# A change to a kernel

A Trainium2 kernel in raw Bass. Each change is traced through the code before it is run; then its result is given, and at the end why.

## The inputs

From the reference program:

~~~python
kernel_name = 'mk_xattn_ffn_d2_seqx_r8_9f516b'
~~~

The reference program's inputs, by name, type and shape:

~~~text
x: float32 [128, 64, 128]
ctx_1024: float32 [128, 64, 128]
L0_ffn_w1: float32 [512, 128]
L0_ffn_conv_w: float32 [512, 1, 3]
L0_ffn_conv_b: float32 [512]
L0_ffn_w2: float32 [128, 512]
L1_ffn_w1: float32 [512, 128]
L1_ffn_w2: float32 [128, 512]
~~~

## The kernel

This version passes the check below. Parts that the changes do not touch are left out, as marked.

~~~python
import concourse.bass as bass
from concourse import mybir
from contextlib import ExitStack
import numpy as np
F32 = mybir.dt.float32
F16 = mybir.dt.float16
ALU = mybir.AluOpType
ACT = mybir.ActivationFunctionType
AX = mybir.AxisListType
P = 128
NB, SEQ, D = 128, 64, 128
HID = 512
HEADS, HD = 16, 8
TILES = NB * SEQ // P
G = 4
NG = TILES // G
SPG = G * P // SEQ
CH = HID // P
SLOT = 32
VW = 2 * (2 * HD + 1)
AVN = 96
EPS = 1e-5
MAGIC = 1.5 * 2 ** 23
HALF_MAGIC = 1.5 * 2 ** 10
C_CREDIT = 1
HBANK = (1, 2, 6, 7)
BACK_LAG = {"B": 3, "D": 3}
LEAD = 2
CBUF = 4
# ... lines 30 to 43 stand in the diff
    es = ExitStack()
    def sb(name, shape, dt=F32):
        return es.enter_context(nc.sbuf_tensor(name, shape, dt))
    def sem(name):
        return es.enter_context(nc.semaphore(name))
    xg = x.rearrange("b s d -> (b s) d").rearrange("(t p) d -> p t d", p=P)
    cg = ctx_.rearrange("b s d -> (b s) d").rearrange("(t p) d -> p t d", p=P)
    og = out.rearrange("b s d -> (b s) d").rearrange("(t p) d -> p t d", p=P)
    with es:
        X = sb("X", [P, TILES, D])
        tables = sb("tables", [P, 5, D])
        cosq, sinq, cosk, sink, ident = (tables[:, n, :] for n in range(5))
        pad16 = sb("pad16", [P, 2 * HEADS * SLOT + D], F16)
        qpad, kpad = pad16[:, 0:HEADS * SLOT], pad16[:, HEADS * SLOT:2 * HEADS * SLOT]
        ident16 = pad16[:, 2 * HEADS * SLOT:]
        wall = sb("wall", [P, 4, HID])
        tern = sb("tern", [P, 4, HID], F16)
        wsum = sb("wsum", [P, 4])
        wscale = sb("wscale", [P, 4])
        wrec = sb("wrec", [P, 4])
        ones = sb("ones", [P, P])
        ones33 = sb("ones33", [33, P], F16)
        cw = sb("cw", [P, CH, 3])
        cwhl = sb("cwhl", [P, 2, CH, 3])
        cwh16 = sb("cwh16", [P, CH, 3], F16)
        cb = sb("cb", [1, HID])
        cbs = sb("cbs", [1, HID])
        cbl = sb("cbl", [1, HID], F16)
        bias33 = sb("bias33", [33, HID], F16)
        wk = sb("wk", [P, 2, 3, CH, D], F16)
        convT = sb("convT", [P, 2, 3, HID], F16)
        wT = sb("wT", [P, 3, HID], F16)
# ... lines 76 to 82 left out
        spare2 = sb("spare2", [P, 1])
        mhalf = sb("mhalf", [P, G])
        n = sb("n", [P, 2, G, D])
        ctxb = sb("ctxb", [P, CBUF, G, D])
# ... lines 87 to 95 left out
        vT = sb("vT", [P, 2, 3, 2, SPG, SEQ], F16)
# ... lines 97 to 105 left out
        rb = sb("rb", [P, G, D])
        qr = sb("qr", [P, G, D])
        kr = sb("kr", [P, G, D])
        qp = sb("qp", [P, 2, G, HEADS, SLOT], F16)
        kp = sb("kp", [P, 2, G, HEADS, SLOT], F16)
        vx = sb("vx", [P, 2, G, HEADS // 2 * VW + AVN - VW])
        qT4 = sb("qT4", [P, 2, 4, P], F16)
        kbd = sb("kbd", [P, G, 4, 2, 4, SEQ], F16)
        q2T = sb("q2T", [P, 2, 4, P], F16)
        pT = sb("pT", [P, 2, 2 * HID])
        nm = sb("nm", [P, 2, HEADS])
        rden = sb("rden", [P, HEADS // 2, 2])
        O = sb("O", [P, 2, G, D])
# ... lines 119 to 129 stand in the diff
        rstd_ready = {s: sem(f"rstd_ready_{s}") for s in stages}
        n_ready = {s: sem(f"n_ready_{s}") for s in stages}
# ... lines 132 to 141 stand in the diff
        f = {}
        for s in "BD":
            f[s] = {k: sem(f"{k}_{s}") for k in
                    ("q_chain", "v_hi", "front", "front_tr", "front_T", "hid", "hid_act", "h_chain", "h_scale", "h_q",
# ... lines 146 to 152 stand in the diff
        c_rden, c_o, c_mh, c_vx = sem("c_rden"), sem("c_o"), sem("c_mh"), sem("c_vx")
        block = es.enter_context(nc.Block())
        def xs(i):
            return X[:, bass.ds(i * G, G), :]
        def xt_(i, t):
            return X[:, bass.ds(i * G + t, 1), :].rearrange("p a d -> p (a d)")
        def nth(i, c):
            return (i - c) // CBUF + 1
        def later(i, t, d):
# ... lines 162 to 190 stand in the diff
                sp.dma_start(og[:, bass.ds(i * G, G), :], xs(i)).then_inc(out_sem, 16)
            sp.wait_ge(out_sem, 16 * NG)
        @block.vector
# ... lines 194 to 252 stand in the diff
                v.wait_ge(ln_chain[s], 2 * i + 1)
                V.tensor_copy(spare[:, :], stats[:, 0, 0:1])
                for t in range(G):
                    o = V.bn_aggr(mv[:, t, :], stats[:, t, :])
                o.then_inc(ln_chain[s], 1)
                v.wait_ge(ln_chain[s], 2 * i + 2)
                V.tensor_scalar(nmean[:, :], mv[:, :, 0], -1.0, None, ALU.mult)
                V.tensor_scalar(veps[:, :], mv[:, :, 1], EPS, None, ALU.add).then_inc(var_ready[s], 1)
            def a_evac(i):
                v.wait_ge(a_ntr, i + 1)
                wait(v, a_x1, i)
                V.tensor_copy(nT[:, :, :], ps[:, 0, :].rearrange("p (t q) -> p t q", t=G)).then_inc(a_nT, 1)
            def a_body(i, c):
                if there(i + 2):
                    ln_stats("A", i + 2)
                if there(i - 1):
                    v.wait_ge(a_o, i)
                    V.tensor_tensor(xs(i - 1), xs(i - 1), ps[:, 3, :].rearrange("p (t d) -> p t d", t=G), ALU.add).then_inc(x_done["A"], 1)
                if there(i):
                    v.wait_ge(a_g, i + 1)
                    for b in range(2):
                        r = slice(SEQ * b, SEQ * (b + 1))
                        o = V.tensor_tensor(hbd[r, :, SEQ * b:SEQ * (b + 1)], ps[r, 2, 0:G * SEQ].rearrange("p (t q) -> p t q", t=G),
                                            g1[r, :, :], ALU.mult)
# ... lines 277 to 284 stand in the diff
                m1 = 0 if s == "B" else 2
                qc = 5 if s == "B" else 3
                def in_abs(i, p):
                    v.wait_ge(n_ready[s], i + 1)
                    V.tensor_reduce(nabs[:, :], n[:, p, :, :], AX.X, ALU.max, apply_absolute_value=True).then_inc(w["q_chain"], 1)
                def scale_in(i, p):
                    v.wait_ge(w["q_chain"], qc * i + 1)
                    V.tensor_scalar(nabs[:, :], nabs[:, :], 1e-5, 1.0 / 127.0, ALU.max, ALU.mult).then_inc(w["q_chain"], 1)
                    v.wait_ge(w["q_chain"], qc * i + 2)
                    V.reciprocal(qs[:, :], nabs[:, :]).then_inc(w["q_chain"], 1)
                    if s == "D":
                        V.tensor_scalar(rsc[:, p, :], nabs[:, :], wscale[:, m1:m1 + 1], None, ALU.mult).then_inc(w["in_scale"], 1)
# ... lines 297 to 310 left out
                def hid_max(i, t):
                    T = 4 * i + t
                    v.wait_ge(w["hid_act"], T + 1)
                    V.tensor_reduce(habs[:, t:t + 1], h[:, t, :], AX.X, ALU.max, apply_absolute_value=True).then_inc(w["h_chain"], 1)
                def hid_scale(i, t):
                    T = 4 * i + t
                    v.wait_ge(w["h_chain"], 2 * T + 1)
                    V.tensor_scalar(hinv[:, t:t + 1], habs[:, t:t + 1], 1e-5, 1.0 / 127.0, ALU.max, ALU.mult).then_inc(w["h_chain"], 1)
                    v.wait_ge(w["h_chain"], 2 * T + 2)
                    V.reciprocal(hs[:, t:t + 1], hinv[:, t:t + 1]).then_inc(w["h_scale"], 1)
                def add_out(i, p):
# ... lines 322 to 325 left out
                    o.then_inc(x_done[s], 1)
                def body(i, c):
                    p = c % 2
                    if there(i - 2):
                        add_out(i - 2, p)
                    if there(i + 1):
                        in_abs(i + 1, 1 - p)
                        scale_in(i + 1, 1 - p)
                        quant_in(i + 1, 1 - p)
                    if there(i):
                        hid_max(i, 0)
                        hid_scale(i, 0)
                    if there(i):
                        hid_max(i, 1)
                        hid_scale(i, 1)
                    if there(i + 2):
                        ln_stats(s, i + 2)
                    if there(i):
                        hid_max(i, 2)
                        hid_scale(i, 2)
# ... lines 346 to 358 stand in the diff
                    for g_ in range(3):
                        rows = slice(SLOT * g_, SLOT * (g_ + 1))
                        o = V.tensor_copy(kbd[rows, u, :, :, g_, :].rearrange("p r b j -> p (r b) j"),
                                          bank16(4)[rows, 0:HID].rearrange("p (u j) -> p u j", j=SEQ))
                    o.then_inc(c_kT, 1)
                def maxima(T, p, t):
                    v.wait_ge(c_s1, T + 1)
                    V.tensor_reduce(nm[:, t % 2, :], ps[:, 0:2, :].rearrange("p a (u j) -> p (a u) j", j=SEQ),
                                    AX.X, ALU.max, negate=True).then_inc(c_max, 1)
                    v.wait_ge(c_max, T + 1)
                    V.tensor_copy(qp[:, p, t, :, 28], nm[:, t % 2, :]).then_inc(c_mh, 1)
                    v.wait_ge(c_mh, T + 1)
                    V.tensor_tensor(qp[:, p, t, :, 29], nm[:, t % 2, :], qp[:, p, t, :, 28], ALU.subtract).then_inc(c_m, 1)
                def normalise(T, p, t, i):
                    v.wait_ge(c_av, T + 1)
                    av = ps[:, 6, 0:HEADS // 2 * VW].rearrange("p (h b w) -> p h b w", h=HEADS // 2, b=2)
                    V.reciprocal(rden[:, :, :], av[:, :, :, 2 * HD]).then_inc(c_rden, 1)
                    if t == 0:
                        wait(v, x_done["C"], C_CREDIT + (i - 1))
                    v.wait_ge(c_rden, T + 1)
                    for b in range(2):
                        for hp in range(2):
                            src = slice(SEQ * hp, SEQ * (hp + 1))
                            o = V.tensor_tensor(
                                O[SEQ * b:SEQ * (b + 1), p, t, :].rearrange("p (h w d) -> p h w d", w=2, d=HD)[:, :, hp, :],
                                av[src, :, b, HD * hp:HD * (hp + 1)],
                                rden[src, :, b:b + 1].broadcast_to([SEQ, HEADS // 2, HD]), ALU.mult)
                    o.then_inc(c_o, 1)
                def body(i, c):
                    p = c % 2
                    for t in range(G):
                        T = G * i + t
                        if there(i - 1):
                            normalise(T - 4, 1 - p, t, i - 1)
                        g1_, t1 = later(i, t, 1)
                        if there(g1_):
                            evac_k(T + 1, t1)
                        if t == 0 and there(i + 2):
# ... lines 397 to 408 stand in the diff
            def power(s, i):
                g.wait_ge(var_ready[s], i + 1)
                POOL.tensor_tensor(rstd[:, :], veps[:, :], mhalf[:, :], ALU.pow).then_inc(rstd_ready[s], 1)
                g.wait_ge(rstd_ready[s], 2 * i + 1)
                POOL.tensor_tensor(nbias[:, :], nmean[:, :], rstd[:, :], ALU.mult).then_inc(rstd_ready[s], 1)
            def a_body(i, c):
                if there(i + 2):
                    power("A", i + 2)
            def ffn(s):
                w = f[s]
                lag = BACK_LAG[s]
                m2 = 1 if s == "B" else 3
                def low(i):
                    g.wait_ge(w["v_hi"], i + 1)
                    POOL.tensor_tensor(vhl[:, 1, :, :], vq[:, :, :], vhl[:, 0, :, :], ALU.subtract).then_inc(w["front"], 1)
                def quant_in(i, p):
                    g.wait_ge(w["in_scale"], i + 1)
                    wait(g, w["front_tr"], i)
                    POOL.tensor_tensor(spare2[:, :], qs[:, 0:1], qs[:, 0:1], ALU.mult)
                    for t in range(G):
                        o = POOL.tensor_scalar(vhl[:, 0, t, :], n[:, p, t, :], qs[:, t:t + 1], HALF_MAGIC, ALU.mult, ALU.add)
                    o.then_inc(w["front"], 1)
                def quant(i, t, p):
                    T = 4 * i + t
                    g.wait_ge(w["h_scale"], T + 1)
                    wait(g, w["h_tr"], T - 3)
                    POOL.tensor_tensor(hr[:, G * p + t:G * p + t + 1], hinv[:, t:t + 1], wscale[:, m2:m2 + 1], ALU.mult)
                    POOL.tensor_scalar(hq[:, t, :], h[:, t, :], hs[:, t:t + 1], HALF_MAGIC, ALU.mult, ALU.add).then_inc(w["h_q"], 1)
                def body(i, c):
                    p = c % 2
                    if there(i + 1):
                        if s == "B":
                            low(i + 1)
                        else:
                            quant_in(i + 1, 1 - p)
                    if there(i):
                        quant(i, 0, p)
                    if there(i):
                        quant(i, 1, p)
                    if there(i + 2):
                        power(s, i + 2)
# ... lines 450 to 456 stand in the diff
                        return a.unsqueeze(1).broadcast_to([P, G, D])
                    POOL.tensor_tensor(ra[:, :, :], src, table(cos), ALU.mult)
                    for w in range(2):
                        for t in range(G):
                            s_ = src[:, t, :].rearrange("p (h w d) -> p h w d", w=2, d=HD // 2)[:, :, 1 - w, :]
                            t_ = sin.rearrange("p (h w d) -> p h w d", w=2, d=HD // 2)[:, :, w, :]
                            d_ = rb[:, t, :].rearrange("p (h w d) -> p h w d", w=2, d=HD // 2)[:, :, w, :]
                            o = POOL.tensor_tensor(d_, s_, t_, ALU.mult)
                    o.then_inc(c_rope, 1)
                def rope_q(i, p):
                    g.wait_ge(n_ready["C"], i + 1)
                    rope(i, n[:, p, :, :], cosq, sinq)
                    g.wait_ge(c_rope, 2 * i + 2)
                    wait(g, c_lo, 2 * i)
                    POOL.tensor_tensor(qr[:, :, :], ra[:, :, :], rb[:, :, :], ALU.add).then_inc(c_qr, 1)
                    g.wait_ge(c_qr, i + 1)
                def rope_k(i, c):
                    g.wait_ge(c_ctx[c], 16 * nth(i, c))
                    rope(i, ctxb[:, c, :, :], cosk, sink)
                    g.wait_ge(c_rope, 2 * i + 1)
                    wait(g, c_lo, 2 * i - 1)
                    POOL.tensor_tensor(kr[:, :, :], ra[:, :, :], rb[:, :, :], ALU.add).then_inc(c_kr, 1)
                    g.wait_ge(c_kr, i + 1)
                g.sem_inc(x_done["C"], C_CREDIT)
                def add(i, p):
                    g.wait_ge(c_o, 4 * i + 4)
                    POOL.tensor_tensor(xs(i), xs(i), O[:, p, :, :], ALU.add).then_inc(x_done["C"], 1)
                def low_k(i, p):
                    g.wait_ge(c_hik, i + 1)
                    POOL.tensor_tensor(kp[:, p, :, :, 16:24].rearrange("p t h d -> p (t h) d"), kr[:, :, :].rearrange("p t (h d) -> p (t h) d", d=HD),
                                       kp[:, p, :, :, 0:8].rearrange("p t h d -> p (t h) d"), ALU.subtract).then_inc(c_lo, 1)
                def low_q(i, p):
                    g.wait_ge(c_hiq, i + 1)
                    POOL.tensor_tensor(qp[:, p, :, :, 8:16].rearrange("p t h d -> p (t h) d"), qr[:, :, :].rearrange("p t (h d) -> p (t h) d", d=HD),
                                       qp[:, p, :, :, 0:8].rearrange("p t h d -> p (t h) d"), ALU.subtract).then_inc(c_lo, 1)
                def body(i, c):
                    p = c % 2
                    if there(i + 1):
                        low_k(i + 1, 1 - p)
                    if there(i + 2):
                        power("C", i + 2)
                        rope_k(i + 2, (c + 2) % CBUF)
                    if there(i + 1):
                        low_q(i + 1, 1 - p)
                    if there(i + 2):
# ... lines 502 to 518 stand in the diff
                    o = S.activation(n[:, p, t, :], xt_(i, t), ACT.Identity, bias=nbias[:, t:t + 1], scale=rstd[:, t:t + 1])
                o.then_inc(n_ready[s], 1)
            def a_body(i, c):
                p = c % 2
                if there(i):
                    a.wait_ge(a_x1, i + 1)
                    wait(a, a_h, i)
                    S.activation(g1[:, :, :], ps[:, 2, 0:G * SEQ].rearrange("p (t q) -> p t q", t=G), ACT.Gelu_apprx_tanh).then_inc(a_g, 1)
                if there(i + 1):
                    a.wait_ge(a_ctr, i + 2)
                    S.copy(cT[:, :, :], ps[:, 1, :].rearrange("p (t q) -> p t q", t=G)).then_inc(a_cT, 1)
# ... lines 530 to 532 left out
            def ffn(s):
                w = f[s]
                lag = BACK_LAG[s]
                taps = 3 if s == "B" else 1
                def front(i, p, tap):
                    a.wait_ge(w["front_tr"], i + 1)
                    if s == "B":
                        src = bank16(0).rearrange("p (b q) -> p b q", q=SEQ)
                        dst = vT[:, p, tap, :, :, :].rearrange("p a b q -> p (a b) q")
                        o = S.copy(dst[:, :, max(1 - tap, 0):SEQ + min(1 - tap, 0)],
                                   src[:, :, max(tap - 1, 0):SEQ + min(tap - 1, 0)])
                    else:
                        o = S.activation(qT[:, p, :, :], bank16(0)[:, 0:HID].rearrange("p (t q) -> p t q", t=G), ACT.Copy, bias=-HALF_MAGIC)
                    o.then_inc(w["front_T"], 1)
                def act(i, t, p):
                    T = 4 * i + t
                    a.wait_ge(w["hid"], T + 1)
                    wait(a, w["h_q"], T - 3)
                    if s == "B":
                        S.activation(h[:, t, :], ps[:, HBANK[t], :], ACT.Silu, scale=wscale[:, 0:1]).then_inc(w["hid_act"], 1)
                    else:
                        S.activation(h[:, t, :], ps[:, HBANK[t], :], ACT.Gelu, scale=rsc[:, p, t:t + 1]).then_inc(w["hid_act"], 1)
                def back(T, k):
                    a.wait_ge(w["h_tr"], T + 1)
                    S.activation(hqT[:, k, :, :], bank16(3)[:, k * HID:(k + 1) * HID].rearrange("p (c q) -> p c q", c=CH), ACT.Copy, bias=-HALF_MAGIC).then_inc(w["h_T"], 1)
                def body(i, c):
                    p = c % 2
                    for t in range(G):
                        T = G * i + t
                        if t == 3 and there(i + 1):
                            for tap in range(min(taps, 2)):
                                front(i + 1, 1 - p, tap)
                        if there(i):
                            act(i, t, p)
                        if t == 3 and there(i + 1) and s == "B":
                            front(i + 1, 1 - p, 2)
                        if there(later(i, t, -lag)[0]):
# ... lines 570 to 576 stand in the diff
                    wait(a, c_q2tr, 4 * (i - 1))
                    q3 = qr[:, :, :].rearrange("p t (h d) -> p (t h) d", d=HD)
                    qd = qp[:, p, :, :, :].rearrange("p t h s -> p (t h) s")
                    S.copy(qd[:, :, 0:8], q3)
                    S.copy(qd[:, :, 16:24], q3).then_inc(c_hiq, 1)
                def high_k(i, p):
                    a.wait_ge(c_kr, i + 1)
                    wait(a, c_ktr, 4 * (i - 1))
                    k3 = kr[:, :, :].rearrange("p t (h d) -> p (t h) d", d=HD)
                    kd = kp[:, p, :, :, :].rearrange("p t h s -> p (t h) s")
                    S.copy(kd[:, :, 0:8], k3)
                    S.copy(kd[:, :, 8:16], k3).then_inc(c_hik, 1)
                def values(i, p, c, b):
# ... lines 590 to 598 left out
                    if b == 1:
                        o.then_inc(c_vx, 1)
                def evac_k(T, u):
                    a.wait_ge(c_ktr, T + 1)
                    wait(a, c_s2, T - 3)
                    S.copy(kbd[3 * SLOT:, u, :, :, 3, :].rearrange("p r b j -> p (r b) j"),
                           bank16(4)[3 * SLOT:, 0:HID].rearrange("p (u j) -> p u j", j=SEQ)).then_inc(c_kTa, 1)
                def evac_q(T, k):
                    a.wait_ge(c_qtr, T + 1)
                    wait(a, c_s1, T - 1)
                    S.copy(qT4[:, k, :, :].rearrange("p r q -> p (r q)"), bank16(7)[:, 0:HID]).then_inc(c_qT, 1)
                def evac_q2(T, k):
                    a.wait_ge(c_q2tr, T + 1)
                    wait(a, c_s2, T - 1)
                    S.copy(q2T[:, k, :, :].rearrange("p r q -> p (r q)"), bank16(5)[:, 0:HID]).then_inc(c_q2T, 1)
                def exps(T, k):
# ... lines 615 to 621 stand in the diff
                        T = G * i + t
                        g1_, t1 = later(i, t, 1)
                        if there(g1_):
                            evac_k(T + 1, t1)
                            evac_q(T + 1, t1 % 2)
                        if there(later(i, t, -1)[0]):
                            evac_q2(T - 1, (t - 1) % 2)
                        if there(later(i, t, -2)[0]):
                            exps(T - 2, t % 2)
                        if there(i + 1):
                            if t == 0:
                                high_k(i + 1, 1 - p)
                            if t == 1:
                                high_q(i + 1, 1 - p)
                            if t >= 2:
# ... lines 637 to 669 stand in the diff
                    t_.wait_ge(a_h, i)
                    wait(t_, x_done["A"], i - 1)
                    for t in range(G):
                        o = T_.matmul(ps[:, 3, t * D:(t + 1) * D], hbd[:, t, :], ctxb[:, (c - 1) % CBUF, t, :], start=True, stop=True)
                    o.then_inc(a_o, 1)
                if there(i):
                    t_.wait_ge(a_nT, i + 1)
                    t_.wait_ge(a_cT, i + 1)
                    for t in range(G):
                        for b in range(2):
                            r = slice(SEQ * b, SEQ * (b + 1))
                            o = T_.matmul(ps[r, 2, t * SEQ:(t + 1) * SEQ], cT[:, t, r], nT[:, t, r], start=True, stop=True)
                    o.then_inc(a_x1, 1)
                if there(i + 1):
                    t_.wait_ge(a_ctx[(c + 1) % CBUF], 16 * nth(i + 1, (c + 1) % CBUF))
# ... lines 685 to 687 left out
                    t_.wait_ge(n_ready["A"], i + 2)
# ... lines 689 to 691 left out
            def ffn(s):
# ... lines 693 to 703 left out
                def hidden(i, t, p):
# ... lines 705 to 707 left out
                    if s == "B":
# ... lines 709 to 716 left out
                        T_.matmul(hid, ones33[:, :], bias33[:, :], start=False, stop=True).then_inc(w["hid"], 1)
                    else:
                        if t == 0:
                            t_.wait_ge(w["front_T"], i + 1)
                        T_.matmul(hid, qT[:, p, t, :], wT[:, 1, :], start=True, stop=True).then_inc(w["hid"], 1)
# ... lines 722 to 728 left out
                def mm2(T, t, i, p):
                    k = t % 2
                    t_.wait_ge(w["h_T"], T + 1)
                    if t == 0:
                        wait(t_, x_done[s], i - 1)
# ... lines 734 to 738 left out
                def body(i, c):
                    p = c % 2
                    for t in range(G):
                        T = G * i + t
                        if there(i):
                            hidden(i, t, p)
                        g3, t3 = later(i, t, -lag - 1)
                        if there(g3):
                            mm2(T - lag - 1, t3, g3, p if t > lag else 1 - p)
                        g2, t2 = later(i, t, -lag)
                        if there(g2):
# ... lines 750 to 756 stand in the diff
                        o = T_.transpose(bank16(bank)[:, r * P:(r + 1) * P], src[:, p, t, 4 * r:4 * r + 4, :].rearrange("p h s -> p (h s)"), ident16)
                    o.then_inc(done, 1)
                def tr_kq(T, p, t, i):
                    if t == 0:
                        t_.wait_ge(c_lo, 2 * i + 2)
                    wait(t_, c_kT, T)
                    wait(t_, c_kTa, T)
                    tr(kp, 4, p, t, c_ktr)
                    wait(t_, c_qT, T)
                    tr(qp, 7, p, t, c_qtr)
# ... lines 767 to 781 left out
                def s2(T, k, t):
                    t_.wait_ge(c_q2T, T + 1)
                    wait(t_, c_exp, T)
                    for r in range(4):
                        for b in range(2):
                            c = slice(SEQ * b, SEQ * (b + 1))
                            for h_ in range(4):
                                at = ((r % 2) * 4 + h_) * SEQ
# ... lines 790 to 799 left out
                def body(i, c):
                    p = c % 2
                    for t in range(G):
                        T = G * i + t
                        if there(i):
                            s1(T, t % 2, t)
                        g1_, t1 = later(i, t, 1)
                        if there(g1_):
                            tr_kq(T + 1, p if t1 else 1 - p, t1, g1_)
                        gm, tm = later(i, t, -1)
                        if there(gm):
                            tr_q2(T - 1, p if t else 1 - p, tm)
                        gm, tm = later(i, t, -2)
                        if there(gm):
                            s2(T - 2, t % 2, tm)
                        gm, tm = later(i, t, -3)
                        if there(gm):
# ... lines 817 to 831 stand in the diff
    fr = np.outer(np.arange(SEQ, dtype=f4), inv).astype(f4)
    emb = np.concatenate([fr, fr], -1)
    sign = np.concatenate([-np.ones(HD // 2, f4), np.ones(HD // 2, f4)])
    cos = np.tile(np.cos(emb), (2, HEADS)).astype(f4)
    sin = np.tile(np.sin(emb) * sign, (2, HEADS)).astype(f4)
    sc = f4(1.0 / np.sqrt(f4(HD)))
    tab = np.concatenate([cos * sc, sin * sc, cos, sin, np.eye(P, dtype=f4)], 1).astype(f4)
    slope = np.array([2.0 ** (-8.0 * i / HEADS) for i in range(1, HEADS + 1)], f4)
    pos = (np.arange(P) % SEQ).astype(f4)
    b = (pos[:, None] * slope[None, :]).astype(f4)
    hi = b.astype(f2)
    lo = (b - hi.astype(f4)).astype(f2)
# ... lines 844 to 849 left out
    pads = np.concatenate([q.reshape(P, -1), k.reshape(P, -1), np.eye(P, dtype=f2)], 1)
    return tab, pads
_INS = ["x", "ctx_1024", "L0_ffn_w1", "L0_ffn_conv_w", "L0_ffn_conv_b", "L0_ffn_w2", "L1_ffn_w1", "L1_ffn_w2"]
def kernel(**inputs):
# ... lines 854 to 856 left out
    tab, pads = constants()
# ... lines 858 to 864 left out
~~~

## The check

Each version is built for the chip and then run in the instruction-level simulator with its race detector on. The run must end, and the outputs must be finite and agree with the reference within bounds. A version can fail by a data race, a semaphore race, a deadlock, NaN or inf, wrong values, a read of memory that it has not written, or a refusal by the build. The simulator fills memory that was never written with NaN and refuses most reads of bytes that still belong to an earlier tile.

## Change 1, to the kernel above

~~~diff
--- before.py
+++ after.py
@@ -30,14 +30,32 @@
 def wait(eng, sem, count):
     if not (isinstance(count, int) and count <= 0):
         eng.wait_ge(sem, count)
-def over_groups(eng, body):
-    for i in range(-LEAD, LEAD):
-        body(i, i % CBUF)
-    with eng.Fori(0, (NG - 2 * LEAD) // CBUF) as j:
-        for u in range(LEAD, LEAD + CBUF):
-            body(CBUF * j + u, u % CBUF)
-    for i in range(NG - LEAD, NG + LEAD):
-        body(i, i % CBUF)
+def run_stages(eng, bodies, between, extra):
+    names = list(bodies)
+    if names[0] != "A":
+        for i in sorted(extra):
+            extra[i]()
+    def one(s, i):
+        bodies[s](i, i % CBUF)
+        if s == "A" and i in extra:
+            extra[i]()
+    for k, s in enumerate(names):
+        if k == 0:
+            one(s, -2)
+            one(s, -1)
+        for i in range(LEAD):
+            one(s, i)
+        with eng.Fori(0, (NG - 2 * LEAD) // CBUF) as j:
+            for u in range(LEAD, LEAD + CBUF):
+                bodies[s](CBUF * j + u, u % CBUF)
+        for i in range(NG - LEAD, NG):
+            one(s, i)
+        for i in range(LEAD):
+            if k + 1 < len(names):
+                bodies[names[k + 1]](i - LEAD, (i - LEAD) % CBUF)
+            one(s, NG + i)
+        if k + 1 < len(names):
+            between(names[k + 1])
 def there(i):
     return not isinstance(i, int) or 0 <= i < NG
 def program(nc, x, ctx_, w1a, conv_w, conv_b, w2a, w1b, w2b, tab, pads, out, stages="ABCD"):
@@ -119,11 +137,11 @@
         ps = es.enter_context(nc.psum_tensor("ps", [P, 8, 512], F32))
         def bank16(b):
             return ps[:, b, :].bitcast(F16)
-        x_in, tab_in, pad_in, w_in = sem("x_in"), sem("tab_in"), sem("pad_in"), sem("w_in")
+        x_in = [sem(f"x_in{k}") for k in range(3)]
+        tab_in, pad_in, w_in, slots_in, zeros = sem("tab_in"), sem("pad_in"), sem("w_in"), sem("slots_in"), sem("zeros")
         bias_in, sets = sem("bias_in"), sem("sets")
         w_abs, w_tot, w_dve, w_ready = sem("w_abs"), sem("w_tot"), sem("w_dve"), sem("w_ready")
         w_tr, w_ev = sem("w_tr"), sem("w_ev")
-        weights_done = sem("weights_done")
         out_sem = sem("out_sem")
         ln_chain = {s: sem(f"ln_chain_{s}") for s in stages}
         var_ready = {s: sem(f"var_ready_{s}") for s in stages}
@@ -132,10 +150,7 @@
         x_done = {s: sem(f"x_done_{s}") for s in stages}
         before = {s: stages[k - 1] if k else None for k, s in enumerate(stages)}
         def stage_start(eng, s):
-            if before[s]:
-                eng.wait_ge(x_done[before[s]], NG + (C_CREDIT if before[s] == "C" else 0))
-            else:
-                eng.wait_ge(weights_done, 1)
+            eng.wait_ge(x_done[before[s]], NG + (C_CREDIT if before[s] == "C" else 0))
         a_ctx = [sem(f"a_ctx{c}") for c in range(CBUF)]
         a_ntr, a_ctr, a_nT, a_cT = sem("a_ntr"), sem("a_ctr"), sem("a_nT"), sem("a_cT")
         a_x1, a_g, a_h, a_o = sem("a_x1"), sem("a_g"), sem("a_h"), sem("a_o")
@@ -146,7 +161,7 @@
                      "h_tr", "h_T", "o_done", "in_scale")}
         c_ctx = [sem(f"c_ctx{c}") for c in range(CBUF)]
         c_rope, c_qr, c_kr = sem("c_rope"), sem("c_qr"), sem("c_kr")
-        c_hiq, c_hik, c_lo, c_pads = sem("c_hiq"), sem("c_hik"), sem("c_lo"), sem("c_pads")
+        c_hiq, c_hik, c_lo = sem("c_hiq"), sem("c_hik"), sem("c_lo")
         c_qtr, c_ktr, c_qT, c_kT, c_kTa = sem("c_qtr"), sem("c_ktr"), sem("c_qT"), sem("c_kT"), sem("c_kTa")
         c_s1, c_max, c_m = sem("c_s1"), sem("c_max"), sem("c_m")
         c_q2tr, c_q2T, c_s2, c_exp, c_av = sem("c_q2tr"), sem("c_q2T"), sem("c_s2"), sem("c_exp"), sem("c_av")
@@ -162,29 +177,40 @@
             return i + (t + d) // G, (t + d) % G
         @block.sync
         def _(sp):
-            sp.dma_start(wall[:, 0, :].rearrange("p (c d) -> p c d", c=CH), w1a.rearrange("(c p) d -> p c d", p=P)).then_inc(w_in, 16)
-            sp.dma_start(wall[:, 1, :], w2a).then_inc(w_in, 16)
-            sp.dma_start(wall[:, 2, :].rearrange("p (c d) -> p c d", c=CH), w1b.rearrange("(c p) d -> p c d", p=P)).then_inc(w_in, 16)
-            sp.dma_start(wall[:, 3, :], w2b).then_inc(w_in, 16)
-            sp.dma_start(cw[:, :, :], conv_w.rearrange("(c p) o k -> p c (o k)", p=P)).then_inc(w_in, 16)
-            sp.dma_start(cb[:, :], conv_b.rearrange("(a n) -> a n", a=1)).then_inc(w_in, 16)
-            sp.dma_start(tables[:, :, :], tab.rearrange("p (n d) -> p n d", n=5)).then_inc(tab_in, 16)
-            sp.dma_start(pad16[:, :], pads).then_inc(pad_in, 16)
-            sp.dma_start(X[:, :, :], xg).then_inc(x_in, 16)
-            sp.wait_ge(w_ready, 1)
-            sp.dma_start(bias33[32:33, :], cbl[:, :]).then_inc(bias_in, 16)
-            def ctx_loads(s, arrived, used):
-                stage_start(sp, s)
-                for i in range(CBUF):
-                    sp.dma_start(ctxb[:, i, :, :], cg[:, i * G:(i + 1) * G, :]).then_inc(arrived[i], 16)
+            def x_load(k, lo, hi):
+                sp.dma_start(X[:, lo * G:hi * G, :], xg[:, lo * G:hi * G, :]).then_inc(x_in[k], 16)
+            def ctx_load(i, arrived):
+                sp.dma_start(ctxb[:, i, :, :], cg[:, i * G:(i + 1) * G, :]).then_inc(arrived[i], 16)
+            def ctx_ring(arrived, used):
                 with sp.Fori(0, NG // CBUF - 1) as j:
                     for c in range(CBUF):
                         sp.wait_ge(used, CBUF * j + (c + 1))
                         sp.dma_start(ctxb[:, c, :, :], cg[:, bass.ds(j * (CBUF * G) + (CBUF + c) * G, G), :]).then_inc(arrived[c], 16)
+            x_load(0, 0, 2)
+            sp.dma_start(tables[:, :, :], tab.rearrange("p (n d) -> p n d", n=5)).then_inc(tab_in, 16)
             if "A" in stages:
-                ctx_loads("A", a_ctx, a_o)
+                ctx_load(0, a_ctx)
+                ctx_load(1, a_ctx)
+            x_load(1, 2, 3)
+            if "A" in stages:
+                ctx_load(2, a_ctx)
+                ctx_load(3, a_ctx)
+            x_load(2, 3, NG)
+            sp.dma_start(pad16[:, :], pads).then_inc(pad_in, 16)
+            for buf, at in ((qp, 0), (kp, HEADS * SLOT)):
+                for p in range(2):
+                    for t in range(G):
+                        sp.dma_start(buf[:, p, t, :, :].rearrange("p h s -> p (h s)"), pads[:, at:at + HEADS * SLOT]).then_inc(slots_in, 16)
+            if "A" in stages:
+                ctx_ring(a_ctx, a_o)
+            sp.wait_ge(w_ready, 1)
+            sp.dma_start(bias33[32:33, :], cbl[:, :]).then_inc(bias_in, 16)
             if "C" in stages:
-                ctx_loads("C", c_ctx, c_vx)
+                if "A" in stages:
+                    sp.wait_ge(a_o, NG)
+                for i in range(CBUF):
+                    ctx_load(i, c_ctx)
+                ctx_ring(c_ctx, c_vx)
             last = stages[-1]
             with sp.Fori(0, NG) as i:
                 sp.wait_ge(x_done[last], i + 1 + (C_CREDIT if last == "C" else 0))
@@ -194,59 +220,49 @@
         def _(v):
             V = nc.vector
             V.memset(ones[:, :], 1.0)
-            V.memset(mhalf[:, :], -0.5)
             V.memset(hbd[:, :, :], 0.0)
             V.memset(ones33[:, :], 1.0)
-            V.memset(bias33[:, :], 0.0)
-            V.memset(vT[:, :, :, :, :, :], 0.0)
-            V.memset(kbd[:, :, :, :, :, :], 0.0)
-            V.memset(vx[:, :, :, :], 0.0).then_inc(sets, 1)
-            v.wait_ge(sets, 1)
-            for b in range(2):
-                V.memset(vx[SEQ * b:SEQ * (b + 1), :, :, 0:HEADS // 2 * VW].rearrange(
-                    "p a t (h w) -> p (a t) h w", w=VW)[:, :, :, b * (2 * HD + 1) + 2 * HD], 1.0).then_inc(sets, 1)
-            v.wait_ge(w_in, 6 * 16)
-            V.tensor_reduce(wsum[:, :], wall[:, :, :], AX.X, ALU.add, apply_absolute_value=True).then_inc(w_abs, 1)
-            v.wait_ge(w_tot, 1)
-            V.tensor_scalar(wscale[:, :], ps[:, 0, 0:4], 1.0 / (HID * D), 1e-5, ALU.mult, ALU.max).then_inc(w_dve, 1)
-            v.wait_ge(w_dve, 1)
-            V.reciprocal(wrec[:, :], wscale[:, :]).then_inc(w_dve, 1)
-            v.wait_ge(w_dve, 2)
-            for m in range(4):
-                t = V.tensor_scalar(wall[:, m, :], wall[:, m, :], wrec[:, m:m + 1], MAGIC, ALU.mult, ALU.add)
-            t.then_inc(w_dve, 1)
-            v.wait_ge(w_dve, 3)
-            V.tensor_scalar(wall[:, :, :], wall[:, :, :], -MAGIC, 1.0, ALU.add, ALU.min).then_inc(w_dve, 1)
-            v.wait_ge(w_dve, 4)
-            V.tensor_scalar(tern[:, :, :], wall[:, :, :], -1.0, None, ALU.max)
-            V.tensor_copy(cwh16[:, :, :], cw[:, :, :])
-            V.tensor_scalar(cbs[:, :], cb[:, :], wrec[0:1, 0:1], None, ALU.mult).then_inc(w_dve, 1)
-            v.wait_ge(w_dve, 5)
-            V.tensor_copy(cwhl[:, 0, :, :], cwh16[:, :, :])
-            V.tensor_tensor(cwhl[:, 1, :, :], cw[:, :, :], cwh16[:, :, :], ALU.subtract)
-            V.tensor_copy(bias33[0:1, :], cbs[:, :]).then_inc(w_dve, 1)
-            v.wait_ge(w_dve, 6)
-            V.tensor_tensor(cbl[:, :], cbs[:, :], bias33[0:1, :], ALU.subtract).then_inc(w_ready, 1)
-            for hl in range(2):
-                for k in range(3):
-                    for c in range(CH):
-                        t = V.tensor_scalar(wk[:, hl, k, c, :], tern[:, 0, c * D:(c + 1) * D],
-                                            cwhl[:, hl, c, k:k + 1], None, ALU.mult)
-            t.then_inc(w_ready, 1)
-            v.wait_ge(w_tr, 1)
-            for b in range(3):
-                V.tensor_copy(convT[:, :, :, :].rearrange("p a k n -> p (a k n)")[:, b * 1024:(b + 1) * 1024], bank16(1 + b))
-            V.tensor_copy(wT[:, 0:2, :].rearrange("p a n -> p (a n)"), bank16(4))
-            V.tensor_copy(wT[:, 2, :], bank16(5)[:, 0:HID]).then_inc(w_ev, 1)
-            v.wait_ge(w_ev, 1)
-            v.wait_ge(bias_in, 16)
-            v.wait_ge(tab_in, 16)
-            v.wait_ge(pad_in, 16)
-            v.wait_ge(sets, 3)
-            v.wait_ge(x_in, 16)
-            V.memset(wsum[:, :], 0.0).then_inc(weights_done, 1)
+            V.memset(bias33[:, :], 0.0).then_inc(sets, 1)
+            def weight_sums():
+                v.wait_ge(sets, 1)
+                v.wait_ge(w_in, 6 * 16)
+                V.tensor_reduce(wsum[:, :], wall[:, :, :], AX.X, ALU.add, apply_absolute_value=True).then_inc(w_abs, 1)
+            def weight_scales():
+                v.wait_ge(w_tot, 1)
+                V.tensor_scalar(wscale[:, :], ps[:, 7, 0:4], 1.0 / (HID * D), 1e-5, ALU.mult, ALU.max).then_inc(w_dve, 1)
+                v.wait_ge(w_dve, 1)
+                V.reciprocal(wrec[:, :], wscale[:, :]).then_inc(w_dve, 1)
+                v.wait_ge(w_dve, 2)
+                for m in range(4):
+                    t = V.tensor_scalar(wall[:, m, :], wall[:, m, :], wrec[:, m:m + 1], MAGIC, ALU.mult, ALU.add)
+                t.then_inc(w_dve, 1)
+                v.wait_ge(w_dve, 3)
+                V.tensor_scalar(wall[:, :, :], wall[:, :, :], -MAGIC, 1.0, ALU.add, ALU.min).then_inc(w_dve, 1)
+            def weight_ternary():
+                v.wait_ge(w_dve, 4)
+                V.tensor_scalar(tern[:, :, :], wall[:, :, :], -1.0, None, ALU.max)
+                V.tensor_copy(cwh16[:, :, :], cw[:, :, :])
+                V.tensor_scalar(cbs[:, :], cb[:, :], wrec[0:1, 0:1], None, ALU.mult).then_inc(w_dve, 1)
+                v.wait_ge(w_dve, 5)
+                V.tensor_copy(cwhl[:, 0, :, :], cwh16[:, :, :])
+                V.tensor_tensor(cwhl[:, 1, :, :], cw[:, :, :], cwh16[:, :, :], ALU.subtract)
+                V.tensor_copy(bias33[0:1, :], cbs[:, :]).then_inc(w_dve, 1)
+                v.wait_ge(w_dve, 6)
+                V.tensor_tensor(cbl[:, :], cbs[:, :], bias33[0:1, :], ALU.subtract).then_inc(w_ready, 1)
+            def weight_conv():
+                for hl in range(2):
+                    for k in range(3):
+                        for c in range(CH):
+                            t = V.tensor_scalar(wk[:, hl, k, c, :], tern[:, 0, c * D:(c + 1) * D],
+                                                cwhl[:, hl, c, k:k + 1], None, ALU.mult)
+                t.then_inc(w_ready, 1)
             def ln_stats(s, i):
                 wait(v, n_ready[s], i)
+                if isinstance(i, int) and i < LEAD and before[s]:
+                    v.wait_ge(x_done[before[s]], i + 1 + (C_CREDIT if before[s] == "C" else 0))
+                if isinstance(i, int) and not before[s]:
+                    for k in {0: [0], 2: [1], 3: [2]}.get(i, []):
+                        v.wait_ge(x_in[k], 16)
                 for t in range(G):
                     o = V.bn_stats(stats[:, t, :], xt_(i, t))
                 o.then_inc(ln_chain[s], 1)
@@ -277,8 +293,6 @@
                     o.then_inc(a_h, 1)
                 if there(i + 1):
                     a_evac(i + 1)
-            if "A" in stages:
-                over_groups(v, a_body)
             def ffn(s):
                 w = f[s]
                 lag = BACK_LAG[s]
@@ -346,13 +360,8 @@
                     if there(i):
                         hid_max(i, 3)
                         hid_scale(i, 3)
-                over_groups(v, body)
+                return body
             def c_stage():
-                for p in range(2):
-                    for t in range(G):
-                        V.tensor_copy(qp[:, p, t, :, :].rearrange("p h s -> p (h s)"), qpad)
-                        o = V.tensor_copy(kp[:, p, t, :, :].rearrange("p h s -> p (h s)"), kpad)
-                o.then_inc(c_pads, 1)
                 def evac_k(T, u):
                     v.wait_ge(c_ktr, T + 1)
                     wait(v, c_s2, T - 3)
@@ -397,12 +406,10 @@
                             ln_stats("C", i + 2)
                         if there(i):
                             maxima(T, p, t)
-                over_groups(v, body)
-            for s in stages:
-                if s in "BD":
-                    ffn(s)
-                if s == "C":
-                    c_stage()
+                return body
+            bodies = {s: a_body if s == "A" else c_stage() if s == "C" else ffn(s) for s in stages}
+            run_stages(v, bodies, lambda s: stage_start(v, s), {-2: weight_sums, -1: weight_scales, 0: weight_ternary, 1: weight_conv,
+                                                                17: lambda: v.wait_ge(zeros, 6)})
         @block.gpsimd
         def _(g):
             POOL = nc.gpsimd
@@ -450,7 +457,7 @@
                     if there(i):
                         quant(i, 2, p)
                         quant(i, 3, p)
-                over_groups(g, body)
+                return body
             def c_stage():
                 def rope(i, src, cos, sin):
                     def table(a):
@@ -502,17 +509,32 @@
                         rope_q(i + 2, p)
                     if there(i - 1):
                         add(i - 1, 1 - p)
-                over_groups(g, body)
-            for s in stages:
-                if s == "A":
-                    over_groups(g, a_body)
-                elif s in "BD":
-                    ffn(s)
-                else:
-                    c_stage()
+                return body
+            POOL.memset(spare2[:, :], 0.0)
+            POOL.memset(mhalf[:, :], -0.5).then_inc(zeros, 1)
+            g.wait_ge(zeros, 1)
+            def zero_taps():
+                POOL.memset(vT[:, :, :, :, :, :], 0.0).then_inc(zeros, 1)
+            def zero_keys():
+                POOL.memset(kbd[:, :, :, :, :, :], 0.0).then_inc(zeros, 1)
+            def value_constants():
+                POOL.memset(vx[:, :, :, :], 0.0).then_inc(zeros, 1)
+                g.wait_ge(zeros, 4)
+                for b in range(2):
+                    POOL.memset(vx[SEQ * b:SEQ * (b + 1), :, :, 0:HEADS // 2 * VW].rearrange(
+                        "p a t (h w) -> p (a t) h w", w=VW)[:, :, :, b * (2 * HD + 1) + 2 * HD], 1.0).then_inc(zeros, 1)
+                g.wait_ge(zeros, 6)
+            bodies = {s: a_body if s == "A" else c_stage() if s == "C" else ffn(s) for s in stages}
+            run_stages(g, bodies, lambda s: stage_start(g, s), {-1: zero_taps, 0: zero_keys, 1: value_constants})
         @block.scalar
         def _(a):
             S = nc.scalar
+            S.dma_start(wall[:, 0, :].rearrange("p (c d) -> p c d", c=CH), w1a.rearrange("(c p) d -> p c d", p=P)).then_inc(w_in, 16)
+            S.dma_start(wall[:, 1, :], w2a).then_inc(w_in, 16)
+            S.dma_start(wall[:, 2, :].rearrange("p (c d) -> p c d", c=CH), w1b.rearrange("(c p) d -> p c d", p=P)).then_inc(w_in, 16)
+            S.dma_start(wall[:, 3, :], w2b).then_inc(w_in, 16)
+            S.dma_start(cw[:, :, :], conv_w.rearrange("(c p) o k -> p c (o k)", p=P)).then_inc(w_in, 16)
+            S.dma_start(cb[:, :], conv_b.rearrange("(a n) -> a n", a=1)).then_inc(w_in, 16)
             def ln_apply(s, i, p):
                 a.wait_ge(rstd_ready[s], 2 * i + 2)
                 for t in range(G):
@@ -570,7 +592,7 @@
                             back(T - lag, (t - lag) % 2)
                         if t == 3 and there(i + 2):
                             ln_apply(s, i + 2, p)
-                over_groups(a, body)
+                return body
             def c_stage():
                 def high_q(i, p):
                     a.wait_ge(c_qr, i + 1)
@@ -615,7 +637,6 @@
                     a.wait_ge(c_s2, T + 1)
                     wait(a, c_av, T - 1)
                     S.activation(pT[:, k, :].rearrange("p (g q) -> p g q", g=2), ps[:, 2:4, :], ACT.Exp).then_inc(c_exp, 1)
-                a.wait_ge(c_pads, 1)
                 def body(i, c):
                     p = c % 2
                     for t in range(G):
@@ -637,33 +658,44 @@
                                 values(i + 1, 1 - p, (c + 1) % CBUF, t - 2)
                         if t == 1 and there(i + 2):
                             ln_apply("C", i + 2, p)
-                over_groups(a, body)
-            for s in stages:
-                stage_start(a, s)
-                if s == "A":
-                    over_groups(a, a_body)
-                elif s in "BD":
-                    ffn(s)
-                else:
-                    c_stage()
+                return body
+            def weight_evac():
+                a.wait_ge(w_tr, 1)
+                for b in range(3):
+                    S.copy(convT[:, :, :, :].rearrange("p a k n -> p (a k n)")[:, b * 1024:(b + 1) * 1024], bank16(4 + b))
+                S.copy(wT[:, 0:2, :].rearrange("p a n -> p (a n)"), bank16(7))
+                S.copy(wT[:, 2, :], bank16(2)[:, 0:HID]).then_inc(w_ev, 1)
+                a.wait_ge(zeros, 6)
+                a.wait_ge(slots_in, 2 * 2 * G * 16)
+            bodies = {s: a_body if s == "A" else c_stage() if s == "C" else ffn(s) for s in stages}
+            run_stages(a, bodies, lambda s: stage_start(a, s), {16: weight_evac})
         @block.tensor
         def _(t_):
             T_ = nc.tensor
-            t_.wait_ge(sets, 1)
-            t_.wait_ge(w_abs, 1)
-            T_.matmul(ps[:, 0, 0:4], ones[:, :], wsum[:, :], start=True, stop=True).then_inc(w_tot, 1)
-            t_.wait_ge(pad_in, 16)
-            t_.wait_ge(w_ready, 2)
-            for hl in range(2):
-                for k in range(3):
+            t_.wait_ge(tab_in, 16)
+            def weight_total():
+                t_.wait_ge(sets, 1)
+                t_.wait_ge(w_abs, 1)
+                T_.matmul(ps[:, 7, 0:4], ones[:, :], wsum[:, :], start=True, stop=True).then_inc(w_tot, 1)
+            def weight_transposes():
+                t_.wait_ge(pad_in, 16)
+                t_.wait_ge(w_ready, 2)
+                for hl in range(2):
+                    for k in range(3):
+                        for c in range(CH):
+                            m = (hl * 3 + k) * CH + c
+                            T_.transpose(bank16(4 + m // 8)[:, (m % 8) * P:(m % 8 + 1) * P], wk[:, hl, k, c, :], ident16)
+                for m in range(2):
                     for c in range(CH):
-                        m = (hl * 3 + k) * CH + c
-                        T_.transpose(bank16(1 + m // 8)[:, (m % 8) * P:(m % 8 + 1) * P], wk[:, hl, k, c, :], ident16)
-            for m in range(3):
+                        q = m * CH + c
+                        T_.transpose(bank16(7)[:, q * P:(q + 1) * P], tern[:, m + 1, c * P:(c + 1) * P], ident16)
+            def last_weight_transposes():
                 for c in range(CH):
-                    q = m * CH + c
-                    o = T_.transpose(bank16(4 + q // 8)[:, (q % 8) * P:(q % 8 + 1) * P], tern[:, m + 1, c * P:(c + 1) * P], ident16)
-            o.then_inc(w_tr, 1)
+                    o = T_.transpose(bank16(2)[:, c * P:(c + 1) * P], tern[:, 3, c * P:(c + 1) * P], ident16)
+                o.then_inc(w_tr, 1)
+            def weights_there():
+                t_.wait_ge(w_ev, 1)
+                t_.wait_ge(bias_in, 16)
             def a_body(i, c):
                 p = c % 2
                 if there(i - 1):
@@ -750,7 +782,7 @@
                             tr_back(T - lag, t2)
                         if t == 2 and there(i + 1):
                             front(i + 1, 1 - p)
-                over_groups(t_, body)
+                return body
             def c_stage():
                 def tr(src, bank, p, t, done):
                     for r in range(4):
@@ -817,15 +849,10 @@
                             if tm == 0:
                                 t_.wait_ge(c_vx, gm + 1)
                             av(T - 3, tm % 2, p if t == 3 else 1 - p, tm)
-                over_groups(t_, body)
-            for s in stages:
-                stage_start(t_, s)
-                if s == "A":
-                    over_groups(t_, a_body)
-                elif s in "BD":
-                    ffn(s)
-                else:
-                    c_stage()
+                return body
+            bodies = {s: a_body if s == "A" else c_stage() if s == "C" else ffn(s) for s in stages}
+            run_stages(t_, bodies, lambda s: stage_start(t_, s), {-2: weight_total, 15: weight_transposes,
+                                                                16: last_weight_transposes, 17: weights_there})
 def constants():
     f4, f2 = np.float32, np.float16
     inv = (1.0 / 10000.0 ** (np.arange(0, HD, 2, dtype=f4) / f4(HD))).astype(f4)
~~~

### Trace

1. The hunks, in order.
- `over_groups` becomes `run_stages`: the next stage's bodies -2 and -1 are interleaved with the current stage's bodies 16 and 17. `between` (`stage_start`) follows them, and `extra` hooks run after stage-A bodies.
- Semaphores: `x_in` is split in three, `slots_in` and `zeros` are new, `weights_done` and `c_pads` go.
- Sync: X is loaded in three parts, the ctx loads move early, 16 DMAs fill `qp`/`kp`, and the C ctx loads wait on `a_o >= NG`.
- Vector: weight preparation becomes hooks at A(-2..1), `wscale` is read from bank 7, `ln_stats` gains waits, and the memsets of `mhalf`, `vT`, `kbd`, `vx` leave.
- GpSimd takes those memsets, counted on `zeros`.
- Scalar issues the weight DMAs; `weight_evac` after A(16) reads banks 4 to 7 and 2.
- Tensor: `weight_total` to bank 7, transposes to banks 4 to 7 (A15) and bank 2 (A16), `weights_there` (A17).

2. Order on each engine. TILES = 64, NG = 16, LEAD = 2. The sequence is A(-2), A(-1), A0, A1, loop (12 // 4 = 3 trips, i = 2..13), A14, A15, B(-2), A16, B(-1), A17, `stage_start(B)`, B0 and onward. The hook keys -2, -1, 0, 1, 15, 16, 17 all pass through `one`, so all run. The buffer index for -2 is 2 (p = 0) and for -1 is 3 (p = 1), as before.

3. X arrival. `ln_stats("A", i)` with an int i is reached for i = 0, 1, 2, 3 from A(-2..1). `x_in[0]` covers groups 0 and 1, `x_in[1]` group 2, `x_in[2]` groups 3 to 15. Each has its own semaphore and one DMA. The loop groups come after the wait at i = 3. Scalar's `ln_apply` reads X behind `rstd_ready`, which follows `var_ready`. Covered.

4. Start-up chain: can it deadlock? Tensor A(-2) is empty, then `weight_total` waits `sets >= 1` and `w_abs >= 1`. Vector A(-2) runs `ln_stats(A,0)`, then `weight_sums` raises `w_abs` after `w_in >= 96`; scalar issues those six DMAs before anything else. Vector `weight_scales` after A(-1) needs only `w_tot`. No cycle forms. `ident` is covered by `t_.wait_ge(tab_in, 16)`. GpSimd reads `cosq` and the other tables only in C, behind a long chain from tensor. `zeros` counts: mhalf 1, vT 2, kbd 3, vx 4, two one-columns 6, which matches the waits at 1, 4 and 6. Sync waits `w_ready >= 1` after the ring, long after `weight_ternary`.

5. Shared LayerNorm buffers at the A to B seam. `stats`, `mv`, `nmean`, `veps`, `rstd`, `nbias` are shared, and `wait(v, n_ready[s], i)` is empty for i = 0. Is `nmean` rewritten by `ln_stats(B,0)` before group A15 has used it? `ln_stats(A,15)` runs in vector A13. Vector A14 runs `a_evac(15)`, waiting `a_ntr >= 16`, and tensor A14 waits `n_ready["A"] >= 16`. `ln_stats(B,0)` comes after vector A15, so the last A `ln_apply` is complete. `n[:, 0]` and `n[:, 1]` were last read by those transposes, so the same wait closes them.

6. Bank 2 at A16. Vector A15 reads `ps[r, 2]` and raises `a_h` to 16. Tensor A16 opens with `t_.wait_ge(a_h, 16)`, and `last_weight_transposes` follows it. Scalar's gelu read precedes `a_g`, which precedes `a_h`. Bank 7 was read by `weight_scales` before `w_ready`, and `weight_transposes` waits `w_ready >= 2`. Tensor writes of banks 2, 6 and 7 in B0 (HBANK) follow `weights_there` with `w_ev >= 1`. All ordered.

7. Scalar B(-1) and A16. Scalar B(-2) only runs `ln_apply(B,0)`. `weight_evac` waits `w_tr`, which tensor A16 raises after vector A15 and the `x_done["A"] >= 15` that vector A15 also gives. Vector B(-1) needs `n_ready["B"] >= 1` from scalar B(-2), which is earlier. Scalar B(-1) `front` writes `vT` after `a.wait_ge(zeros, 6)`. Tensor B(-1) writes bank 0; the vector read `a_evac(15)` raised `a_nT` to 16, which tensor A15 waited for. Closed.

8. B to C seam, scalar. C(-2) runs before B16 and calls `ln_apply("C", 0, p=0)`, writing `n[:, 0]`. It follows `ln_stats(C,0)` in vector C(-2), after vector B15. The vector reads of n in B end at `quant_in(15)` in B14, and the `var_ready`/`rstd_ready` chain orders them. The lines of `quant_in` are left out.

9. B to C seam, ctx. Sync waits `a_o >= 16` and loads four slots. `rope_k` waits `c_ctx[c]`, with `nth(0,0) = 1`. `g.sem_inc(x_done["C"], C_CREDIT)` is now emitted at the start, when `bodies` is built, and the counts are unchanged. `high_k(0)` on scalar follows the `slots_in >= 256` wait, and `low_k` follows `c_hik`.

10. B to C seam, tensor and PSUM. Tensor C(-1), t = 3: `later(-1, 3, 1)` = (0, 0), so `tr_kq(0, ...)` writes banks 4 and 7, between B16 and B17. Its waits: `c_lo >= 2`; those on `c_kT`, `c_kTa`, `c_qT` are empty at T = 0. Bank 7 is HBANK[3], read by scalar `act(15,3)`. Tensor B16 runs `tr_back(63)` at t = 2 (T - 3 = 63), which depends on `h_q`, itself behind `hid_act`. So bank 7 is free.

11. Bank 4 at the same point. In B, bank 0 is front, banks 1, 2, 6, 7 are hidden and bank 3 is `back`, which leaves 4 and 5 for `mm2`. `mm2` waits `x_done[s] >= i - 1`, and `add_out(i - 2, p)` shares parity with i, which fits a double buffer by p. Lines 322 to 325 and 734 to 738, with the bank numbers, are left out. Group 14 (p = 0) is added in vector B16, group 15 (p = 1) in vector B17. `mm2` for group 15 runs in tensor B16 (T - 4 = 60..63).

12. Is `tr_kq(0)` ordered after `add_out(14)`? Follow `c_lo >= 2`. GpSimd C(-1) `low_q(0)` waits `c_hiq` from scalar C(-1), which follows scalar B16. Scalar B16 `back(61..63)` waits `h_tr`, which leads to GpSimd B15 `quant` and vector B15. GpSimd C(-1) also runs `power("C", 1)` before `low_q(0)`, waiting `var_ready["C"] >= 2`. That comes from `ln_stats(C,1)` in vector C(-1), after vector B16 and the semaphore-waited chain inside `ln_stats`. Group 14's buffer is therefore read first. If p = 0 maps to bank 4, the write is safe; bank 5 is first written by `tr_q2` after `stage_start`. Vector `evac_k(0)` reads bank 4 after `c_ktr`.

13. C to D seam. D(-2) and D(-1) write `n` while C drains. `n` for C15 was read by `rope_q(15)` in GpSimd C13, ahead of `power(D,0)`. `ln_stats(D,i)` waits `x_done["C"] >= i + 2`, which includes the credit. Tensor D(-1) `front(0)` writes bank 0, which `maxima(63)` read in vector C15. Tensor C16 `tr_q2(63)` depends on `c_m`, whose wait lies in left-out lines, and `front` itself depends on `in_scale` from vector D(-1), after vector C15. Ordered. `vhl`, `qs`, `nabs` were last used in B, before `stage_start(C)`.

14. New operands. GpSimd memsets target SBUF only, at partitions 0 and 64; the `vx` overwrite waits `zeros >= 4`. The `spare2` memset has no increment of its own but precedes `mhalf`'s increment and the wait at 1. Scalar fp16 copies read PSUM and write SBUF. `hbd` and `ones` precede the `sets` increment that `weight_sums` waits for. `qpad`/`kpad` stay unused, and no space is added.

15. Weighing. No printed line shows an unordered access, a cycle or a miscount. The riskiest new access is `tr_kq(0)` writing bank 4 inside B's drain, closed by `t_.wait_ge(c_lo, 2)` through `power("C", 1)`, given the unseen bank choice of `mm2`. Whether the `spare2` write, ordered only by a later instruction's increment, could draw a race report is left here as a doubt. The forecast is a pass, with a data race as the next most likely outcome.

Verdict before the run: it passes the check (chance of passing: 57 in 100).

### Result

The version passed the check.

## Why change 1 passed

A near version failed with a data race:

~~~text
PsumBankConflict: PSUM bank conflict (core 0): PE WRITE(ps) and the earlier Activation READ(ps) both use PSUM bank 2, partitions 0-31, and nothing orders them: the earlier instruction is Activation instruction #102 and engine PE is only synchronized with Activation instructions through #101.
Prior Instruction I-4684 : ACT Activation wait:S[a_h]>=15 out=[dt.float32@g1_set:[[256, 128], [1, 256]]] in=[dt.float32@ps_set+1024:[[4096, 128], [1, 256]], 0, 1, 0] func=ActivationFunctionType.Gelu_apprx_tanh  update:S[a_g]++1
[cut]
~~~

From that version to this one:

~~~diff
--- before.py
+++ after.py
@@ -665,5 +665,5 @@
                     S.copy(convT[:, :, :, :].rearrange("p a k n -> p (a k n)")[:, b * 1024:(b + 1) * 1024], bank16(4 + b))
                 S.copy(wT[:, 0:2, :].rearrange("p a n -> p (a n)"), bank16(7))
-                S.copy(wT[:, 2, :], bank16(2)[:, HID:2 * HID]).then_inc(w_ev, 1)
+                S.copy(wT[:, 2, :], bank16(2)[:, 0:HID]).then_inc(w_ev, 1)
                 a.wait_ge(zeros, 6)
                 a.wait_ge(slots_in, 2 * 2 * G * 16)
@@ -686,9 +686,11 @@
                             m = (hl * 3 + k) * CH + c
                             T_.transpose(bank16(4 + m // 8)[:, (m % 8) * P:(m % 8 + 1) * P], wk[:, hl, k, c, :], ident16)
-                for m in range(3):
+                for m in range(2):
                     for c in range(CH):
                         q = m * CH + c
-                        o = T_.transpose(bank16(7 if q < 8 else 2)[:, (q if q < 8 else q - 4) * P:(q + 1 if q < 8 else q - 3) * P],
-                                         tern[:, m + 1, c * P:(c + 1) * P], ident16)
+                        T_.transpose(bank16(7)[:, q * P:(q + 1) * P], tern[:, m + 1, c * P:(c + 1) * P], ident16)
+            def last_weight_transposes():
+                for c in range(CH):
+                    o = T_.transpose(bank16(2)[:, c * P:(c + 1) * P], tern[:, 3, c * P:(c + 1) * P], ident16)
                 o.then_inc(w_tr, 1)
             def weights_there():
@@ -850,5 +852,6 @@
                 return body
             bodies = {s: a_body if s == "A" else c_stage() if s == "C" else ffn(s) for s in stages}
-            run_stages(t_, bodies, lambda s: stage_start(t_, s), {-2: weight_total, 15: weight_transposes, 17: weights_there})
+            run_stages(t_, bodies, lambda s: stage_start(t_, s), {-2: weight_total, 15: weight_transposes,
+                                                                16: last_weight_transposes, 17: weights_there})
 def constants():
     f4, f2 = np.float32, np.float16
~~~

The tightest place is PSUM bank 2, which stage A still uses for its last group while the weight transposes borrow it. The rule comes from the Trainium skill, "PSUM — Partial Sum Buffer": two engines must be kept apart by bank and quadrant, not by address, and the message applies the same rule.

In the near version, `weight_transposes` ran after tensor body 15 and wrote `bank16(2)[:, HID:2 * HID]`. Those columns are disjoint from `ps[:, 2, 0:G * SEQ]`, but the bank is the same. That body ends by raising `a_x1` to 16, which releases the gelu of group 15. The message names that read, I-4684 with `wait:S[a_h]>=15`. The tensor engine had waited only `a_h >= 15`, which covers the gelu of group 14. The message's text for the PE write is cut; it is likely one of the four `tern[:, 3]` transposes.

This version moves those four into `last_weight_transposes`, hooked at 16. Body 16 opens with `t_.wait_ge(a_h, i)`, so `a_h >= 16`. The vector engine raises that count on its own bank 2 read, after `v.wait_ge(a_g, i + 1)`, and `a_g` reaches 16 on the gelu of group 15. Both readers are therefore finished, so columns `0:HID` may be overwritten. The next write to bank 2 follows `t_.wait_ge(w_ev, 1)`. A chip run: not run.

The trace in hindsight. Step 6 decided it: the chain gelu, `a_g`, `a_h >= 16` before `last_weight_transposes` is the order the near version lacked.

The count in step 3, "reached for i = 0, 1, 2, 3", stands: outside the loop, bodies 14 and 15 ask for 16 and 17, which `there` rejects. No step that the verdict rests on is false. The words "stay unused" in step 14 are loose: the removed copies in `c_stage` read `qpad` and `kpad` before this change, and only this change leaves them unused.

Steps 8, 11, 12 and 13 rested on left-out lines; the banks 4 and 5 for `mm2` were inferred, not read. The run settles, for the simulator only, the doubts on `tr_kq(0)` into bank 4 and on the `spare2` memset.

To carry over. When set-up matmuls or transposes are moved into a running stage and borrow a PSUM bank that the stage still uses, check that a tensor-engine wait ahead of them covers the last trip's readers of that bank on every other engine. Disjoint columns of the same bank and quadrant give no protection.
